# A change to a kernel

A Trainium2 kernel in raw Bass. Each change is traced through the code before it is run; then its result is given, and at the end why.

## The inputs

From the reference program:

~~~python
kernel_name = 'mk_metaformer_d4_conv_nhwc128_r4_5825f9'
~~~

The reference program's inputs, by name, type and shape:

~~~text
x: float32 [32, 16, 16, 32]
L0_conv_w_qkv: float32 [32, 384]
L0_conv_w_out: float32 [128, 32]
L0_conv_b_out: float32 [32]
L0_conv_ln_scale: float32 [32]
L0_ffn_sigma: float32 [16]
L0_ffn_phi: float32 [1024, 16]
L0_ffn_M_u: float32 [4, 3, 32, 32]
L0_ffn_M_phi_plus: float32 [4, 16, 32, 32]
L0_ffn_M_phi_minus: float32 [4, 16, 32, 32]
L0_ffn_log_weights: float32 [4]
L0_ffn_gumbel: float32 [4]
L1_conv_Wa1: float32 [32, 16]
L1_conv_ba1: float32 [16]
L1_conv_Wa2: float32 [32, 16]
L1_conv_ba2: float32 [16]
L1_conv_Wb1: float32 [32, 16]
L1_conv_bb1: float32 [16]
L1_conv_Wb2: float32 [32, 16]
L1_conv_bb2: float32 [16]
L1_conv_ln2_g: float32 [16]
L1_conv_ln2_b: float32 [16]
L1_conv_Wg: float32 [32, 32]
L1_conv_bg: float32 [32]
L1_conv_Wz: float32 [16, 32]
L1_conv_bz: float32 [32]
L1_ffn_W: float32 [32, 32]
L1_ffn_V: float32 [32, 32]
L1_ffn_gamma: float32 [32]
L1_ffn_beta: float32 [32]
L2_conv_W: float32 [9, 32, 32]
L2_ffn_gate_w: float32 [16, 32]
L2_ffn_gate_b: float32 [16]
L2_ffn_weight1: float32 [16, 33, 128]
L2_ffn_weight2: float32 [16, 129, 32]
L3_conv_W: float32 [9, 32, 32]
L3_ffn_W: float32 [32, 32]
L3_ffn_V: float32 [32, 32]
L3_ffn_gamma: float32 [32]
L3_ffn_beta: float32 [32]
~~~

## The kernel

This version passes the check below. Parts that the changes do not touch are left out, as marked.

~~~python
import math
from contextlib import ExitStack
import numpy as np
import concourse.bass as bass
from concourse import mybir
F32 = mybir.dt.float32
I32 = mybir.dt.int32
ALU = mybir.AluOpType
ACT = mybir.ActivationFunctionType
AX = mybir.AxisListType.X
P = 128
B, H, W, C = 32, 16, 16, 32
T = H * W
NQ = P // C
G = B // NQ
NT = T // NQ
CH = 4
BANK = G * T // CH
# ... lines 19 to 22 left out
FRACS = 4
AR = 3
CT = 16
E, HID, TOPK = 16, 128, 8
# ... lines 27 to 33 stand in the diff
FILT_FROM = 5
BUSY_DRAIN = 1
ACT_BD, ACT_BD_FIRST = 3, 2
RES = 8
# ... lines 38 to 45 left out
TRI_ORDER = [2, 3, 0, 1]
DFT_BANKS = [6, 7, 0, 1, 2, 5, 3, 7]
FILTER_ROWS = [(at + to, rows) for at in (0, 64)
               for to, rows in ((0, slice(0, KF)), (KF, slice(64, 64 + AR)), (KF + AR, slice(KF + AR, 64)))]
# ... lines 50 to 53 left out
CONSTS = [("centre", P), ("mean32", P), ("ident", P), ("quarter", P), ("ones", 1), ("par16", 8)]
# ... lines 55 to 57 left out
W_LATE = [("wa", P), ("wb", P), ("wg", P), ("ab_bias", 4 * CT), ("bg", 1), ("wz", 8 * C), ("wz_rows", P), ("g2", 1),
# ... lines 59 to 64 left out
def fourier():
# ... lines 66 to 69 left out
    near = np.concatenate([cos, -inner, inner, middle], axis=1)
    parts = {"near": near, "far": near * np.tile((-1.0) ** np.arange(FREQ), 4),
             "tok": np.concatenate([cos, np.where(first, flip[:, None], -sin)], axis=1),
             "back": np.concatenate([np.where(first[:, None], 1.0, 2.0) * cos.T,
                                     np.where(first[:, None], flip, -2.0 * sin.T)], axis=1) / T}
    return np.concatenate([parts[n] for n, _ in W_FFT], axis=1).astype(np.float32)
def build(nc, force_steps=False, **d):
    x, out = d["x"], d["out"]
    with ExitStack() as ctx:
# ... lines 79 to 85 left out
        xn = sb("xn", [P, G * T])
        xnQ = xn[:, :].rearrange("p (g t) -> p g t", g=G)
# ... lines 88 to 90 left out
        rs = sb("rs", [P, 2, BANK])
# ... lines 92 to 99 left out
        bank = ctx.enter_context(nc.psum_tensor("bank", [P, 8, BANK], F32))
# ... lines 101 to 108 left out
        centre = c_["centre"]
# ... lines 110 to 156 left out
        wz_rows, b2 = c_["wz_rows"][0:CT, :], c_["b2"][0:CT, :]
        bz2 = sb("bz2", [P, 1])
# ... lines 159 to 167 left out
        def S(name):
            if name not in s:
                s[name] = sem(name)
            return s[name]
# ... lines 172 to 177 left out
        def flat(a, j):
            return a[:, j * BANK:(j + 1) * BANK]
        xQf = xQ[:, :, :].rearrange("p g t -> p (g t)")
        xRf = xR[:, :, :].rearrange("p t b -> p (t b)")
        LN_TRI, LN_RNN = 3, 4
        def grid_cols(a, k):
            return a.rearrange("p (n j) -> p n j", j=W)[:, :, 4 * k:4 * k + 4]
        LN_EPS = [LN_CONV, LN_TOK, LN_TOK, LN_CONV, LN_TOK, LN_CONV, LN_TOK, LN_CONV, LN_TOK]
        def ln_at(k):
            return CH * k - (3 if k > 2 else 0)
        def norm_of(i):
            return i // CH if i < ln_at(2) + 1 else (i + 3) // CH
        def var_bank(i):
            return [2, 4, 6, 4, 6, 6, 6, 6, 6][norm_of(i)] + i % 2
# ... lines 192 to 198 stand in the diff
            pe.wait_ge(S("ln_squared"), i + 1)
            if i >= 2:
                pe.wait_ge(S("ln_logged"), i - 1)
            pe.matmul(bank[:, var_bank(i), :], mean32, sq[:, i % 2, :], start=True, stop=True)\
                .then_inc(S("ln_var"), 1)
        def ln_pe(pe, k, src, ready, centre_of=ln_centre):
            ready(0)
            centre_of(pe, ln_at(k), src(0))
            for j in range(CH):
# ... lines 208 to 210 left out
                ln_spread(pe, ln_at(k) + j)
        def ln_centre_r(pe, i, src):
            q = i - ln_at(norm_of(i))
            for r in range(NQ):
                last = pe.matmul(bank[C * r:C * r + C, q, :], centre[:, C * q:C * q + C], src[:, :, r:T:NQ],
                                 start=True, stop=True)
            last.then_inc(S("ln_centred"), 1)
        def ln_pe_r(pe, k, src, ready):
# ... lines 219 to 223 left out
            def centre_of(pe, i, s):
                q = i - ln_at(norm_of(i))
                if q >= STRIP_Q:
                    ln_centre(pe, i, strips[:, q - STRIP_Q, :])
# ... lines 228 to 230 left out
        def centre_images(pe, k, j):
            for q in range(STRIP_Q):
                for r in range(NQ):
                    last = pe.matmul(bank[C * r:C * r + C, q, 2 * TC * j:2 * TC * j + 2 * TC],
                                     centre[:, C * q:C * q + C], xQ[:, 2 * j:2 * j + 2, r:T:NQ], start=True, stop=True)
                if j == CH - 1:
                    last.then_inc(S("ln_centred"), 1)
        def ln_pe_images(pe, k):
            def centre_strip(q):
                pe.wait_ge(S("strips"), NQ_STRIPS * R_NORMS.index(k) + q - STRIP_Q + 1)
                ln_centre(pe, ln_at(k) + q, strips[:, q - STRIP_Q, :])
            ln_spread(pe, ln_at(k))
            centre_strip(2)
            ln_spread(pe, ln_at(k) + 1)
            centre_strip(3)
            ln_spread(pe, ln_at(k) + 2)
            ln_spread(pe, ln_at(k) + 3)
# ... lines 248 to 254 left out
        def centre_tok(pe, j):
            for g in (2 * j, 2 * j + 1):
                for h in range(2):
                    at_ = 2 * (g % 2) + h
                    last = pe.matmul(bank[:, j, at_ * P:at_ * P + P], xQ[:, g, HT * h:HT * h + HT], centre,
                                     start=True, stop=True)
            last.then_inc(S("tok_centred"), 1)
        def centre_rows(pe):
            for q in range(NQ):
                for r in range(NQ):
                    last = pe.matmul(bank[C * r:C * r + C, CH, q * P:q * P + P], centre[:, C * q:C * q + C],
                                     xQ[:, :, r:TC:NQ], start=True, stop=True)
            last.then_inc(S("ln_centred"), 1)
        def ln_apply_r(dve, q, i):
            dve.tensor_tensor(xn[:, :].rearrange("p (n q g) -> p q g n", g=G, q=NQ)[:, q], by_batch(bank[:, q, :]),
                              by_batch(rs[:, i % 2, :]), ALU.mult).then_inc(S("ln_applied"), 1)
        def ln_square(act, i):
            act.wait_ge(S("ln_centred"), i + 1)
            if i >= 2:
                act.wait_ge(S("ln_var"), i - 1)
            act.activation(sq[:, i % 2, :], bank[:, centre_bank(i), :], ACT.Square).then_inc(S("ln_squared"), 1)
        def ln_rstd(act, i):
# ... lines 277 to 279 left out
            act.activation(lnv[:, i % 2, :], bank[:, var_bank(i), :], ACT.Ln, bias=LN_EPS[norm_of(i)])\
                .then_inc(S("ln_logged"), 1)
            act.wait_ge(S("ln_logged"), i + 1)
            if i >= 2:
                act.wait_ge(S("ln_applied"), i - 1)
            act.activation(rs[:, i % 2, :], lnv[:, i % 2, :], ACT.Exp, scale=-0.5).then_inc(S("ln_rstd"), 1)
# ... lines 286 to 291 left out
        def ln_dve(dve, k, apply=None):
            for j in range(CH):
                i = ln_at(k) + j
                dve.wait_ge(S("ln_rstd"), i + 1)
                if apply is None:
                    dve.tensor_tensor(flat(xn, j), bank[:, j, :], rs[:, i % 2, :], ALU.mult)\
                        .then_inc(S("ln_applied"), 1)
# ... lines 299 to 324 left out
        a_bd = cut(64 * 8 * 16).rearrange("p (m g i) -> p m g i", m=64, g=8)
        ab_pre = cut(2048)
# ... lines 327 to 332 left out
        b_s = cut(2048).rearrange("p (m h) -> p m h", h=2 * W)
        zc = cut(1024)
        gate = cut(2048)
        zq = ab_pre[:, 0:1024]
# ... lines 337 to 343 stand in the diff
        z_ = cut(G * T).rearrange("p (h r n g) -> p h r n g", h=2, r=RES, g=HALF)
        y_old = cut(PASS * G).rearrange("p (h n g) -> p h n g", h=2, g=HALF)
        moved = cut(2)
        yT = cut(2 * G * PASS).rearrange("p (k g c) -> p k g c", k=2, g=G)
# ... lines 348 to 365 left out
        ln_src = {0: lambda j: chunkQ(xQ, j), LN_RNN: lambda j: grid_cols(xQf, j)}
# ... lines 367 to 381 left out
        FIRST_OUT, LAST_OUT = slice(LAST_RES + 1, RES), slice(0, LAST_RES + 1)
# ... lines 383 to 394 left out
        def load_x(engine, half, qs):
            gs = slice(G // 2 * half, G // 2 * half + G // 2)
# ... lines 397 to 430 left out
        def _(pool):
            n = [0]
            def link(ins):
                n[0] += 1
                ins.then_inc(S("pool_step"), 1)
                pool.wait_ge(S("pool_step"), n[0])
# ... lines 437 to 440 left out
            def q_normalise(u):
                pool.wait_ge(S("q_weight"), u + 1)
                link(pool.tensor_tensor(qn[:, u % QN, :], qe[:, u % 2, :], qn[:, u % QN, :], ALU.mult))
                pool.sem_inc(S("q_norm"), 1)
            pool.wait_ge(S("sig4"), 1)
            link(pool.tensor_scalar(phi_cols[:, 0:T:2], phi_cols[:, 0:T:2], sig4[:, :], None, ALU.mult))
            link(pool.tensor_scalar(phi_cols[:, 1:T:2], phi_cols[:, 1:T:2], odd_sig4[:, :], None, ALU.mult))
            pool.sem_inc(S("phi_cols"), 1)
            for u in range(U):
                q_normalise(u)
                if u < FRACS - 1:
                    pool.wait_ge(S("wm_scaled"), u + 2)
                    m = wm_raw[:, u + 1, :]
                    link(pool.tensor_tensor(m, m, wm_raw[:, u, :], ALU.add))
# ... lines 455 to 460 left out
            def add_states(i):
# ... lines 462 to 464 left out
                with pool.If(by_steps != 0):
                    pool.wait_ge(S("y_final"), i + 1)
                    for r in range(RES):
# ... lines 468 to 474 stand in the diff
            def guess(i):
                for h in range(2):
                    link(pool.memset(y_[:, h, RES - 1, 1:PASS + 1, :], 0.5))
# ... lines 478 to 484 left out
        def _(pe):
            mm = pe.matmul
            def full(ps, lhsT, rhs):
                return mm(ps, lhsT, rhs, start=True, stop=True)
# ... lines 489 to 495 left out
            def centre_x(j):
                pe.wait_ge(S("xq_in"), j + 1)
                ln_centre(pe, j, ln_src[0](j))
            centre_x(0)
            centre_x(1)
            ln_spread(pe, 0)
            centre_x(2)
            ln_spread(pe, 1)
            centre_x(3)
            def filters(m):
# ... lines 506 to 511 left out
                two = [slice(64 * half, 64 * half + 64) for half in range(2)]
# ... lines 513 to 532 left out
            def filter_spectra():
                pe.wait_ge(S("w_fft_in"), 16)
                pe.wait_ge(S("phi_t"), 1)
                mm(bank[:, 4, :], phi_t[:, 0, :], f_far, start=True, stop=False)
                mm(bank[:, 4, :], phi_t[:, 1, :], f_near, start=False, stop=True)
# ... lines 538 to 540 left out
            def attn_proj(u):
                j, q = divmod(u, NQ)
                pe.wait_ge(S("ln_applied"), j + 1)
                if u >= 1:
                    pe.wait_ge(S("k_exp"), u)
                full(bank[:, 0, :], wk[:, q, :], flat(xn, j)).then_inc(S("k_ps"), 1)
                if u == 0:
                    ln_spread(pe, 2)
                    ln_spread(pe, 3)
                    pe.wait_ge(S("ln_logged"), 3)
                    pe.wait_ge(S("wvo"), 1)
            def attn_q_v(u):
# ... lines 553 to 555 left out
                full(bank[:, 2, :], wq[:, q, :], flat(xn, j)).then_inc(S("q_ps"), 1)
# ... lines 557 to 676 left out
            def way_back(y, at, gs, k, ts):
                n = ts.stop - ts.start
                for g in gs:
                    for r in range(2):
                        for q in range(NQ):
                            last = mm(bank[C * q:C * q + C, k, (g - at) * n:(g - at) * n + n], y[:, r, :, NQ * g + q],
                                      f_back[:, r, ts], start=(r == 0), stop=(r == 1))
                last.then_inc(S("back_f"), 1)
            pe.wait_ge(S("ln_applied"), ln_at(2) + 1)
# ... lines 686 to 688 left out
            frequencies(0, slice(0, P), w_fr[0])
            segment(2, 8, 16).then_inc(S("stu_ps"), 1)
            pe.wait_ge(S("y_f"), 4)
            way_back(y_f, 0, range(0, 4), 0, slice(0, HT))
            way_back(y_f, 4, range(4, 8), 1, slice(0, HT))
            pe.wait_ge(S("stu_rows"), 1)
            frequencies(4, slice(0, 2 * C), w_fr[1])
# ... lines 696 to 701 left out
            def centre_tri(p):
                pe.wait_ge(S("x_stu"), max(1, p))
                ln_centre(pe, ln_at(LN_TRI) + p, tokens(xQ, TRI_ORDER[p]))
# ... lines 705 to 707 left out
            way_back(y_f2, 0, range(G), 1, slice(T // 4, T // 2))
            ln_spread(pe, ln_at(LN_TRI))
            centre_tri(2)
            ln_spread(pe, ln_at(LN_TRI) + 1)
            def a_columns(ms):
                for m in ms:
                    pe.wait_ge(S("ln_applied"), ln_at(LN_TRI) + TRI_ORDER.index(m // 4) + 1)
# ... lines 715 to 721 left out
            ln_spread(pe, ln_at(LN_TRI) + 2)
            a_columns(range(12, 16))
            ln_spread(pe, ln_at(LN_TRI) + 3)
            a_columns(range(0, 4))
            keep_busy(BUSY_TRI[0], 6)
# ... lines 727 to 732 left out
            for j in range(CH):
                last = full(bank[:, j, :], wg, flat(xm, j))
            last.then_inc(S("gate_ps"), 1)
            pe.wait_ge(S("b_pre"), 1)
            keep_busy(BUSY_TRI[1], 6)
            pe.wait_ge(S("a_bd"), 2)
            pe.wait_ge(S("b_s"), 1)
            pe.wait_ge(S("b_zero"), 1)
            for m in range(64):
                at, part = m // 8, m % 8 // 2
                last = mm(bank[C * part:C * part + C, 4 + at // 4, (at % 4) * P:(at % 4 + 1) * P], b_s[:, m, :],
# ... lines 744 to 763 stand in the diff
                for q in range(NQ):
                    last = full(bank[C * q:C * q + C, jj // 4, (jj % 4) * P:(jj % 4 + 1) * P], wz[:, jj % 8, :],
                                zT[:, (2 * q + jj // 8) * P:(2 * q + jj // 8 + 1) * P])
                if jj % 4 == 3:
                    last.then_inc(S("tri_ps"), 1)
# ... lines 769 to 786 stand in the diff
                keep_busy(BUSY_BN[0], 7)
                pe.wait_ge(S("bn_mean_in"), i + 1)
                full(bank[:, 4, 0:1], quarter, mv[:, 0:1]).then_inc(S("bn_mean"), 1)
                keep_busy(BUSY_BN[1], 7)
# ... lines 791 to 795 left out
                def drive(s, h):
                    mm(place(s, h), ident, z_[:, h, s % RES, :, :], start=True, stop=False)
# ... lines 798 to 802 left out
                for s_ in range(STEPS):
                    for h in range(2):
                        if s_ > 0:
                            pe.wait_ge(S(f"step_y{i}{h}"), s_)
                        mm(place(s_, h), rvt[i], before(h, s_ % RES), start=False, stop=True)\
# ... lines 808 to 818 left out
                with pe.If(by_steps != 0):
                    with pe.Fori(0, PASS) as n8:
                        for r in range(RES):
                            mm(bank[:, 6 + r % 2, 0:G], ident, z_[:, :, r, bass.ds(n8, 1), :], start=True, stop=False)
                            pe.wait_ge(S(f"y_step{i}"), n8 * RES + (r + 1))
                            y_at = y_[:, :, RES - 1, bass.ds(n8, 1), :] if r == 0 else y_[:, :, r - 1, bass.ds(n8 + 1, 1), :]
                            mm(bank[:, 6 + r % 2, 0:G], rvt[i], y_at, start=False, stop=True).then_inc(S(f"v_step{i}"), 1)
                    if i == 1:
                        pe.wait_ge(S("y_step1"), T + 1)
                        for r in range(RES):
                            if r >= 1:
                                pe.wait_ge(S("rows_again"), r)
                            for g in range(G):
                                to = bank[0:PASS, 4 + g // HALF, (g % HALF) * P:(g % HALF + 1) * P]
                                mm(to, y_[:, g // HALF, r, 1:PASS + 1, g % HALF], ident, start=True, stop=False)
                                last = mm(to, xQ[:, g, r:T:RES], ident, start=False, stop=True)
# ... lines 835 to 837 left out
            def scan(i, k):
# ... lines 839 to 845 left out
                keep_busy(BUSY_SCAN, 4)
# ... lines 847 to 853 left out
                def centre_next(j):
                    pe.wait_ge(S("x_back"), CH * i + j + 1)
                    ln_centre(pe, ln_at(k + 1) + j, tokens(xQ, j))
                for h in range(1, H):
                    pe.wait_ge(S("row_done"), H * i + h)
                    for w in range(3):
                        last = mm(bank[:, 4 + h % 2, 0:P], band[i][:, w, :], carry[:, h - 1, w:w + 4, :],
# ... lines 861 to 884 left out
            def experts():
                pe.wait_ge(S("ln_applied"), ln_at(7))
# ... lines 887 to 892 left out
                pe.wait_ge(S("ln_applied"), ln_at(7))
# ... lines 894 to 944 left out
        def _(act):
            n = [0]
            def link(ins):
                n[0] += 1
                ins.then_inc(S("act_step"), 1)
                act.wait_ge(S("act_step"), n[0])
            def lnexp():
                act.preload_act_table_set("natural_log_exp_and_others")
# ... lines 953 to 978 left out
            def a_k(u):
# ... lines 980 to 982 left out
                for g in range(2):
                    last = act.activation(kE[:, u % 2, g * T:(g + 1) * T], bank[:, 0, g * T:(g + 1) * T], ACT.Exp,
                                          bias=nkm[:, 2 * u + g:2 * u + g + 1],
                                          accum_out=kz[:, 2 * u + g:2 * u + g + 1])
                last.then_inc(S("k_exp"), 1)
            def a_v(u):
# ... lines 989 to 991 left out
                act.activation(vo[:, u % 2, :], bank[:, 1, :], ACT.Copy).then_inc(S("v_sb"), 1)
            def a_q(u):
# ... lines 994 to 996 left out
                act.activation(qe[:, u % 2, :], qb[:, u % 2, :], ACT.Exp).then_inc(S("q_exp"), 1)
            def a_kn(u):
# ... lines 999 to 1001 left out
                act.activation(kN[:, u % 2, :], bank[:, 3, :], ACT.Copy).then_inc(S("k_rows"), 1)
            def a_y(j):
                act.wait_ge(S("attn_ps"), j + 1)
                act.activation(flat(yb, j), bank[:, 7, :], ACT.Identity, bias=bout).then_inc(S("attn_y"), 1)
# ... lines 1006 to 1014 left out
            for i in range(U + 3):
# ... lines 1016 to 1026 left out
                if i == FILT_FROM - 2:
                    act.wait_ge(S("phi_t_ps"), 1)
                    act.activation(phi_t, bank[:, 4, 0:T].rearrange("p (k n) -> p k n", k=2), ACT.Copy).then_inc(S("phi_t"), 1)
# ... lines 1030 to 1049 left out
            def tok_square(j):
# ... lines 1051 to 1053 left out
                act.activation(sq_t[:, j % 2, :], bank[:, j, :], ACT.Square).then_inc(S("tok_squared"), 1)
            def tok_rstd(j):
                act.wait_ge(S("tok_sum"), j + 1)
                js = slice(16 * j, 16 * j + 16)
                link(act.activation(tst[:, 1, js], tst[:, 0, js], ACT.Ln, bias=LN_TOK, scale=1.0 / C))
                act.activation(tst[:, 2, js], tst[:, 1, js], ACT.Exp, scale=-0.5).then_inc(S("tok_rstd"), 1)
            def keep_spectrum(g):
                act.wait_ge(S("x_f_ps"), g + 1)
                act.activation(x_f[:, g, :, :], bank[:, DFT_BANKS[g], :].rearrange("p (q f) -> p q f", q=NQ), ACT.Copy).then_inc(S("x_f_act"), 1)
# ... lines 1063 to 1082 left out
            act.activation(r_stu, bank[:, 6, :], ACT.Copy).then_inc(S("stu_rows"), 1)
            tri = ln_at(LN_TRI)
# ... lines 1085 to 1097 left out
            def blocks_of_a(gs):
                for g in gs:
                    ins = act.activation(a_bd[:, :, g, :], a_s.rearrange("p (m i) -> p m i", i=16), ACT.Copy,
                                         scale=par16[:, g:g + 1])
# ... lines 1102 to 1106 left out
            for par in range(2):
                last = act.activation(b_s[:, par::2, W * par:W * par + W],
                                      b_in[:, :].rearrange("p (h m) -> p m h", h=16)[:, par::2, :], ACT.Sigmoid)
            last.then_inc(S("b_s"), 1)
# ... lines 1111 to 1127 stand in the diff
                link(act.activation(rst[:, 5:6], bank[:, 5, 0:1], ACT.Ln, bias=LN_TOK))
                act.activation(rst[:, 6:7], rst[:, 5:6], ACT.Exp, scale=-0.5).then_inc(S("bn_rstd"), 1)
                sigmoids()
                for s_ in range(STEPS):
# ... lines 1132 to 1142 left out
                with act.If(by_steps != 0):
# ... lines 1144 to 1152 left out
                    if i == 1:
                        act.wait_ge(S("stored"), 16 * NQ)
                        for r in range(RES):
                            act.wait_ge(S("sums_again"), r + 1)
                            for h in range(2):
                                for q in range(NQ):
                                    last = act.activation(
                                        xN[C * q:C * q + C, HALF * h:HALF * h + HALF, r, :],
                                        bank[0:PASS, 4 + h, :].rearrange("p (g m) -> p g m", g=HALF)[:, :, C * q:C * q + C],
                                        ACT.Copy)
# ... lines 1163 to 1173 left out
            lnexp()
            ln_act(act, 5)
            ln_rows(6)
            def expert_exp(j):
                act.wait_ge(S("moe_max"), j // 2 + 1)
                act.activation(ex[:, j, :], bank[:, 4 + j // 2, (j % 2) * T:(j % 2 + 1) * T], ACT.Exp,
                               bias=mo[:, 52 + j:53 + j], accum_out=mo[:, 4 + j:5 + j]).then_inc(S("moe_exp"), 1)
            def expert_share(j):
                act.wait_ge(S("moe_exp"), j + 1)
                act.wait_ge(S("moe_sum"), j + 1)
                act.activation(ex[:, j, :], ex[:, j, :], ACT.Copy, scale=mo[:, 8 + j:9 + j]).then_inc(S("moe_share"), 1)
# ... lines 1185 to 1193 left out
            act.activation(xtok.rearrange("p g h n -> p (g h n)"), bank[:, 0:4, :].rearrange("p k n -> p (k n)"), ACT.Copy).then_inc(S("xtok"), 1)
            act.wait_ge(S("pmt_ps"), 1)
            act.activation(pmt[:, 0:2].rearrange("p j h n -> p (j h n)"), bank[:, 6, :], ACT.Copy).then_inc(S("pmt"), 1)
            act.preload_act_table_set("gelu_and_others")
            act.wait_ge(S("pool_ps"), 1)
            for q in range(2):
                for par in range(2):
                    last = act.activation(pooled_to(q, par), pooled_of(q, par), ACT.Copy)
# ... lines 1202 to 1211 left out
        def _(dve):
            n = [0]
            def link(ins):
                n[0] += 1
                ins.then_inc(S("dve_step"), 1)
                dve.wait_ge(S("dve_step"), n[0])
# ... lines 1218 to 1223 left out
            def apply_x(j):
                dve.wait_ge(S("ln_rstd"), j + 1)
                dve.tensor_tensor(flat(xn, j), bank[:, centre_bank(j), :], rs[:, j % 2, :], ALU.mult)\
                    .then_inc(S("ln_applied"), 1)
# ... lines 1228 to 1232 left out
            def fraction_weights():
# ... lines 1234 to 1243 left out
                dve.tensor_tensor(fw[:, 7, :], fw[:, 6, :], fw[:, 3, :], ALU.add).then_inc(S("fw_done"), 1)
            apply_x(0)
            def v_k(u):
                dve.wait_ge(S("k_ps"), u + 1)
                dve.tensor_reduce(out=nkm[:, 2 * u:2 * u + 2],
                                  in_=bank[:, 0, :].rearrange("p (g t) -> p g t", g=2),
                                  axis=AX, op=ALU.max, negate=True).then_inc(S("k_max"), 1)
            def v_q(u):
                dve.wait_ge(S("q_ps"), u + 1)
                link(dve.tensor_reduce(out=qm[:, u % 2, :], in_=bank[:, 2, :].rearrange("p (k r) -> p k r", r=32),
                                       axis=AX, op=ALU.max, negate=True, apply_transpose=True))
# ... lines 1255 to 1258 left out
                dve.tensor_tensor(qb[:, u % 2, :], bank[:, 2, :], qb[:, u % 2, :], ALU.add).then_inc(S("q_shift"), 1)
            def v_qw(u):
                dve.wait_ge(S("q_exp"), u + 1)
                link(dve.tensor_reduce(out=qz[:, u % 2, :], in_=qe[:, u % 2, :].rearrange("p (k r) -> p k r", r=32),
                                       axis=AX, op=ALU.add, apply_transpose=True))
# ... lines 1264 to 1269 left out
            def v_ctx(u):
# ... lines 1271 to 1275 left out
                dve.tensor_tensor(cwt[:, u % (2 * NQ), :, :], bank[:, 6, 0:2 * C].rearrange("p (g c) -> p g c", g=2), rz,
                                  ALU.mult).then_inc(S("ctx_sb"), 1)
# ... lines 1278 to 1294 left out
            def attn_apply(j, i):
                dve.tensor_tensor(flat(xn, j), bank[:, j, :], rs[:, i % 2, :], ALU.mult).then_inc(S("ln_applied"), 1)
                dve.wait_ge(S("ln_applied"), i + 1)
                dve.scalar_tensor_tensor(out=flat(xQf, j), in0=flat(xn, j), scalar=lnsc,
                                         in1=flat(xQf, j), op0=ALU.mult, op1=ALU.add).then_inc(S("x_attn"), 1)
            def tok_sum(j):
                dve.wait_ge(S("tok_squared"), j + 1)
                dve.tensor_reduce(out=tst[:, 0, 16 * j:16 * j + 16], in_=sq_t[:, j % 2, :].rearrange("p (m c) -> p m c", c=C),
                                  axis=AX, op=ALU.add).then_inc(S("tok_sum"), 1)
            def tok_apply(j):
                dve.wait_ge(S("tok_rstd"), j + 1)
                r_ = tst[:, 2, 16 * j:16 * j + 16].rearrange("p (m o) -> p m o", o=1).to_broadcast([P, 16, C])
                dve.tensor_tensor(x_tok[:, 2 * j:2 * j + 2, :, :].rearrange("p g h (q c) -> p (g h q) c", c=C),
                                  bank[:, j, :].rearrange("p (m c) -> p m c", c=C), r_, ALU.mult).then_inc(S("x_tok"), 1)
# ... lines 1309 to 1311 left out
            def rows_apply():
                i = ln_at(2)
                dve.wait_ge(S("ln_rstd"), i + 1)
                dve.tensor_tensor(xn[:, 0:BANK].rearrange("p (n q g) -> p q g n", q=NQ, g=G),
                                  bank[:, CH, :].rearrange("p (q g n) -> p q g n", q=NQ, g=G),
                                  rs[:, i % 2, :].rearrange("p (q g n) -> p q g n", q=NQ, g=G), ALU.mult)\
                    .then_inc(S("ln_applied"), 1)
# ... lines 1319 to 1332 left out
            def turn_products(i, y):
                dve.wait_ge(S("y_f_ps"), i + 1)
                y_in = bank[:, 4 * i:4 * i + 4, :].rearrange("p k n -> p (k n)").rearrange("p (n r e) -> p r e n", r=2, e=C)
                for k in range(4):
                    es = slice(C // 2 * (k % 2), C // 2 * (k % 2) + C // 2)
                    dve.transpose(y[:, k // 2, es, :], y_in[:, k // 2, es, :]).then_inc(S("y_f"), 1)
            turn_products(0, y_f)
            for half in range(2):
                dve.wait_ge(S("back_f"), half + 1)
                late = xQ[:, 4 * half:4 * half + 4, HT:T]
                last = dve.tensor_tensor(late, bank[:, half, :].rearrange("p (g t) -> p g t", g=4), late, ALU.add)
# ... lines 1344 to 1347 left out
            dve.tensor_tensor(x0, bank[:, 0, :].rearrange("p (r n g) -> p g n r", r=NQ, g=G), x0, ALU.add)\
                .then_inc(S("x_stu"), 1)
            dve.wait_ge(S("back_f"), 3)
            dve.tensor_tensor(tokens(xQ, 1), by_batch(bank[:, 1, :]), tokens(xQ, 1), ALU.add).then_inc(S("x_stu"), 1)
            def twice(j, i):
                h4 = xnH[:, 4 * j:4 * j + 4, :, :].rearrange("p h g w -> p g h w")
                for out_ in (xm.rearrange("p (w g h) -> p g h w", w=W, g=G)[:, :, 4 * j:4 * j + 4, :], h4):
                    last = dve.tensor_tensor(out_, bank[:, j, :].rearrange("p (g h w) -> p g h w", g=G, w=W),
                                             rs[:, i % 2, :].rearrange("p (g h w) -> p g h w", g=G, w=W), ALU.mult)
                last.then_inc(S("ln_applied"), 1)
            def normalise(p):
                dve.wait_ge(S("ln_rstd"), ln_at(LN_TRI) + p + 1)
                twice(TRI_ORDER[p], ln_at(LN_TRI) + p)
# ... lines 1361 to 1363 left out
            pre4 = ab_pre.rearrange("p (m n) -> p m n", n=2 * CT)
            def add_ab_bias(k, half):
                dve.wait_ge(S("ab_ps"), 2 * k + (half if k else 1 - half) + 1)
                first = 4 * k + 2 * half
                return dve.tensor_tensor(pre4[:, 32 * half:32 * half + 32, :],
                                         bank[:, first:first + 2, :].rearrange("p k (m n) -> p (k m) n", n=2 * CT),
                                         ab_bias[:, k:k + 1, :].to_broadcast([P, 32, 2 * CT]), ALU.add)
# ... lines 1371 to 1373 left out
            for k in range(2):
# ... lines 1375 to 1380 left out
                dve.tensor_tensor((b_in if k else a_in).rearrange("p (m c) -> p m c", c=CT), pre4[:, :, 0:CT], pre4[:, :, CT:2 * CT],
                                  ALU.mult).then_inc(S(["a_in", "b_in"][k]), 1)
            dve.wait_ge(S("a_s"), 1)
            for g in range(ACT_BD, 8):
# ... lines 1385 to 1420 stand in the diff
                dve.wait_ge(S("wx_ps"), CH * i + j + 1)
# ... lines 1422 to 1429 stand in the diff
                for j in range([2, 1][i], CH):
                    statistics(i, j)
                dve.bn_aggr(out=mv[:, :], in_=bst[:, :, :]).then_inc(S("bn_mean_in"), 1)
                dve.wait_ge(S("bn_mean_in"), i + 1)
                dve.wait_ge(S("bn_mean"), i + 1)
                link(dve.tensor_tensor(rst[:, 1:2], mv[:, 0:1], bank[:, 4, 0:1], ALU.subtract))
                dve.scalar_tensor_tensor(out=rst[:, 2:3], in0=rst[:, 1:2], scalar=rst[:, 1:2], in1=mv[:, 1:2],
                                         op0=ALU.mult, op1=ALU.add).then_inc(S("bn_var_in"), 1)
                link(dve.tensor_copy(rst[:, 0:1], bank[:, 4, 0:1]))
                dve.wait_ge(S("bn_rstd"), i + 1)
                link(dve.tensor_tensor(rst[:, 7:8], rst[:, 6:7], rgam[i], ALU.mult))
                link(dve.scalar_tensor_tensor(out=rst[:, 9:10], in0=rst[:, 7:8], scalar=rst[:, 0:1], in1=rbet[i],
                                              op0=ALU.mult, op1=ALU.subtract))
                for r in range(RES):
                    for h in range(2):
                        if i == 0:
                            wx_r = bank[:, r // 4:CH:2, :].rearrange("p k (g n w) -> p n k g w", g=G, w=4)[:, :, :, HALF * h:HALF * h + HALF, r % 4]
                            z_r = z_[:, h, r, :, :].rearrange("p (n k) g -> p n k g", k=2)
                        else:
                            wx_r = bank[:, 0:CH, :].rearrange("p k (g n r) -> p k n g r", g=G, r=RES)[:, :, :, HALF * h:HALF * h + HALF, r]
# ... lines 1450 to 1455 stand in the diff
                def add_rows(r):
                    for h in range(2):
                        last = dve.transpose(yT[:, r % 2, HALF * h:HALF * h + HALF, :],
                                             y_[:, h, r, 1:PASS + 1, :].rearrange("p n g -> p g n"))
                    link(last)
                    dve.tensor_tensor(xN[:, :, r, :], xN[:, :, r, :], yT[:, r % 2, :, :], ALU.add).then_inc(S("x_early"), 1)
                def add_state(r):
                    if i == 0:
                        dve.tensor_tensor(*state_sum(i, r), ALU.add).then_inc(S("x_early"), 1)
# ... lines 1465 to 1476 left out
                link(dve.tensor_reduce(out=moved[:, 0:1], in_=y_old.rearrange("p h n g -> p (h n g)"), axis=AX, op=ALU.max,
# ... lines 1478 to 1486 left out
            def scan(i, k):
# ... lines 1488 to 1494 left out
                dve.wait_ge(S("ln_applied"), ln_at(k + 1))
                dve.tensor_copy(carry[:, 0, 1:5, :], xn[:, 0:P].rearrange("p (w b) -> p w b", b=B)).then_inc(S("row_done"), 1)
                def add_back(j):
                    dve.wait_ge(S("back_ps"), CH * i + j + 1)
                    xo, xi = (tokens(a, j).rearrange("p g (n r) -> p g n r", r=NQ) for a in (xQ, [xsQ, xQ][i]))
                    dve.tensor_tensor(xo, bank[:, j, :].rearrange("p (r n g) -> p g n r", r=NQ, g=G), xi, ALU.add)\
                        .then_inc(S("x_back"), 1)
                def normalise(j):
                    n = ln_at(k + 1) + j
                    dve.wait_ge(S("ln_rstd"), n + 1)
                    dve.tensor_tensor([tokens(xmQ, j), by_batch(flat(xm, j))][i], by_batch(bank[:, j, :]),
                                      by_batch(rs[:, n % 2, :]), ALU.mult)\
                        .then_inc(S("ln_applied"), 1)
                for h in range(1, H):
                    dve.wait_ge(S("row_ps"), (H - 1) * i + h)
                    dve.scalar_tensor_tensor(out=carry[:, h, 1:5, :],
                                             in0=bank[:, 4 + h % 2, 0:P].rearrange("p (w b) -> p w b", b=B), scalar=0.0,
                                             in1=xn[:, h * P:(h + 1) * P].rearrange("p (w b) -> p w b", b=B),
                                             op0=ALU.max, op1=ALU.add).then_inc(S("row_done"), 1)
# ... lines 1514 to 1523 left out
            def experts():
                for half in range(2):
                    two = slice(2 * half, 2 * half + 2)
                    dve.wait_ge(S("gate_l"), half + 1)
                    link(dve.tensor_reduce(out=mo[:, two], in_=bank[:, 4 + half, :].rearrange("p (j t) -> p j t", j=2),
                                           axis=AX, op=ALU.max, negate=True))
                    dve.scalar_tensor_tensor(out=mo[:, 52 + 2 * half:54 + 2 * half], in0=mo[:, two], scalar=gb,
                                             in1=gb.to_broadcast([P, 2]), op0=ALU.subtract, op1=ALU.add)\
# ... lines 1532 to 1565 left out
                for half in range(2):
                    js = slice(2 * half, 2 * half + 2)
                    dve.tensor_tensor(moD[:, js, :, :],
                                      moB[:, js, :].rearrange("p j (m o) -> p j m o", m=1).to_broadcast([P, 2, 8, C]),
                                      par16.rearrange("p (j m o) -> p j m o", j=1, o=1).to_broadcast([P, 2, 8, C]),
                                      ALU.mult).then_inc(S("eo_bd"), 1)
                for j in range(CH):
                    dve.wait_ge(S("moe_ps"), j + 1)
                    dve.tensor_tensor(flat(xQf, j), flat(xQf, j), bank[:, 4 + j, :], ALU.add).then_inc(S("x_moe"), 1)
# ... lines 1575 to 1660 left out
~~~

## The check

Each version is built for the chip and then run in the instruction-level simulator with its race detector on. The run must end, and the outputs must be finite and agree with the reference within bounds. A version can fail by a data race, a semaphore race, a deadlock, NaN or inf, wrong values, a read of memory that it has not written, or a refusal by the build. The simulator fills memory that was never written with NaN and refuses most reads of bytes that still belong to an earlier tile. The race detector takes semaphore waits and drains, with what follows from them, as order. Queue order serves between TensorE's matmuls and transposes, except in the row-tile case below; on another engine it does not order a compute instruction's write after an earlier compute instruction's read, whatever the distance. It also counts as data races, when nothing orders them, two engines on one PSUM bank and 32-partition quadrant, reads included; two matmuls from different row tiles of one tiling mode into one bank and quadrant; and two Pool instructions in which different Q7 cores both read or both write the same 16 partitions, the cores being counted from each operand's start partition. A wait on an engine's compute instruction covers its earlier compute instructions. Most reads of SBUF or PSUM bytes last written under another tensor's name are refused, padding included.

## Change 1, to the kernel above

~~~diff
--- before.py
+++ after.py
@@ -27,7 +27,7 @@
 TAPS = 9
 LN_CONV, LN_TOK = 1e-6, 1e-5
 BUSY = {2: 2, 3: 6, 4: 1, 5: 1, 7: 0}
-BUSY_ATTN, BUSY_TRI, BUSY_SCAN, BUSY_LOGITS = 4, (2, 2, 6, 1), 3, 2
+BUSY_ATTN, BUSY_TRI, BUSY_SCAN, BUSY_LOGITS = 4, (2, 2, 3, 1), 3, 2
 BUSY_ROW, BUSY_START, BUSY_BACK = 1, 3, 1
 BUSY_EXPERTS = (3, 1, 1, 3)
 WX_EARLY = [1, 2]
@@ -192,7 +192,7 @@
         def centre_bank(i):
             k = norm_of(i)
             j = i - ln_at(k)
-            return {0: CH + j, 2: CH + j, LN_TRI: TRI_ORDER[j]}.get(k, j)
+            return {0: CH + j, 2: CH + j, LN_TRI: TRI_ORDER[j], LN_RNN: (4, 5, 0, 3)[j]}.get(k, j)
         def ln_centre(pe, i, src):
             pe.matmul(bank[:, centre_bank(i), :], centre, src, start=True, stop=True).then_inc(S("ln_centred"), 1)
         def ln_spread(pe, i):
@@ -337,7 +337,7 @@
         zn = ab_pre[:, 1024:2048]
         z_cols = zn
         zT = a_bd.rearrange("p m g i -> p (m g i)")[:, 0:1024]
-        upd = a_bd.rearrange("p m g i -> p (m g i)")[:, 2048:4096]
+        upd = ab_pre
         zst = cut(4 * 64).rearrange("p (k n) -> p k n", k=4)
         at[0] = 0
         y_ = cut(G * RES * (PASS + 1)).rearrange("p (h r n g) -> p h r n g", h=2, r=RES, g=HALF)
@@ -468,7 +468,7 @@
                         pool.tensor_tensor(*state_sum(i, r), ALU.add).then_inc(S(f"x_again{i}"), 1)
                         pool.wait_ge(S(f"x_again{i}"), r + 1)
                 pool.sem_inc(S("x_rnn0"), 1)
-            pool.wait_ge(S("x_tri"), CH)
+            pool.wait_ge(S("tri_upd"), CH)
             link(pool.memset(carry[:, :, 0, :], 0.0))
             link(pool.memset(carry[:, :, 5, :], 0.0))
             pool.sem_inc(S("edges"), 1)
@@ -744,20 +744,30 @@
                           a_bd[:, m, :, :], start=(m % 2 == 0), stop=(m % 2 == 1))
                 if m % 32 == 31:
                     last.then_inc(S("z_cols"), 1)
+            def centre_old(k):
+                mm(bank[:, centre_bank(ln_at(LN_RNN) + k), :], centre, ln_src[LN_RNN](k), start=True, stop=False)
+            def centre_update(k):
+                pe.wait_ge(S("tri_upd"), k + 1)
+                mm(bank[:, centre_bank(ln_at(LN_RNN) + k), :], centre, flat(upd, k), start=False, stop=True)\
+                    .then_inc(S("ln_centred"), 1)
             for m in range(8):
                 pe.wait_ge(S("z_cols_sb"), m // 4 + 1)
                 last = pe.transpose(bank[:, 4 + m // 4, (m % 4) * P:(m % 4 + 1) * P], z_cols[:, m * P:(m + 1) * P], ident)
-            last.then_inc(S("z_ps"), 1)
+                if m % 4 == 3:
+                    last.then_inc(S("z_ps"), 1)
             full(bank[:, 6, 0:1], wz_rows, b2).then_inc(S("bz_ps"), 1)
             keep_busy(BUSY_TRI[2], 7)
-            pe.wait_ge(S("z_n"), 1)
             pe.wait_ge(S("bz2"), 1)
             for m in range(8):
+                pe.wait_ge(S("z_n"), m // 4 + 1)
                 last = pe.transpose(bank[:, 6 + m // 4, (m % 4) * P:(m % 4 + 1) * P], zn[:, m * P:(m + 1) * P],
                                     ident)
-            last.then_inc(S("z_tr"), 1)
+                if m % 4 == 3:
+                    last.then_inc(S("z_tr"), 1)
             keep_busy(BUSY_TRI[3], 4)
-            pe.wait_ge(S("z_t"), 1)
+            centre_old(0)
+            centre_old(1)
+            pe.wait_ge(S("z_t"), 2)
             pe.wait_ge(S("wz_g"), 1)
             pe.wait_ge(S("gate"), 1)
             for jj in range(16):
@@ -769,18 +779,19 @@
             def wx(i, k, j):
                 pe.wait_ge(S("ln_applied"), ln_at(k) + j + 1)
                 full(bank[:, j, :], rwt[i], flat([xn, xm][i], j)).then_inc(S("wx_ps"), 1)
-            def centre_cols(k):
-                pe.wait_ge(S("x_tri"), k + 1)
-                ln_centre(pe, ln_at(LN_RNN) + k, ln_src[LN_RNN](k))
-            centre_cols(0)
-            centre_cols(1)
+            centre_update(0)
+            centre_update(1)
+            centre_old(2)
             ln_spread(pe, ln_at(LN_RNN))
-            centre_cols(2)
+            centre_update(2)
             ln_spread(pe, ln_at(LN_RNN) + 1)
-            centre_cols(3)
+            pe.wait_ge(S("tri_upd"), CH)
+            centre_old(3)
+            centre_update(3)
             ln_spread(pe, ln_at(LN_RNN) + 2)
+            ln_spread(pe, ln_at(LN_RNN) + 3)
+            pe.wait_ge(S("ln_applied"), ln_at(LN_RNN) + 3)
             wx(0, LN_RNN, 0)
-            ln_spread(pe, ln_at(LN_RNN) + 3)
             def rnn(i, k):
                 for j in range(WX_EARLY[i], CH):
                     wx(i, k, j)
@@ -1111,17 +1122,22 @@
             blocks_of_a(range(ACT_BD_FIRST, ACT_BD)).then_inc(S("a_bd"), 1)
             act.wait_ge(S("gate_ps"), 1)
             act.activation(gate[:, :], bank[:, 0:4, :], ACT.Sigmoid, bias=bg).then_inc(S("gate"), 1)
-            lnexp()
             for k in range(2):
                 act.wait_ge(S("z_cols"), k + 1)
                 act.activation(flat(z_cols, k), bank[:, 4 + k, :], ACT.Copy).then_inc(S("z_cols_sb"), 1)
-            act.wait_ge(S("z_c"), 1)
-            act.activation(zq[:, :], zc[:, :], ACT.Square).then_inc(S("z_sq"), 1)
-            act.wait_ge(S("z_var"), 1)
-            link(act.activation(zst[:, 2, :], zst[:, 1, :], ACT.Ln, bias=LN_TOK, scale=1.0 / CT))
-            act.activation(zst[:, 3, :], zst[:, 2, :], ACT.Exp, scale=-0.5).then_inc(S("z_rstd"), 1)
-            act.wait_ge(S("z_tr"), 1)
-            act.activation(zT[:, :], bank[:, 6:8, :], ACT.Copy).then_inc(S("z_t"), 1)
+                if k == 0:
+                    lnexp()
+            for k in range(2):
+                act.wait_ge(S("z_c"), k + 1)
+                act.activation(flat(zq, k), flat(zc, k), ACT.Square).then_inc(S("z_sq"), 1)
+            for k in range(2):
+                act.wait_ge(S("z_var"), k + 1)
+                of_half = slice(32 * k, 32 * k + 32)
+                link(act.activation(zst[:, 2, of_half], zst[:, 1, of_half], ACT.Ln, bias=LN_TOK, scale=1.0 / CT))
+                act.activation(zst[:, 3, of_half], zst[:, 2, of_half], ACT.Exp, scale=-0.5).then_inc(S("z_rstd"), 1)
+            for k in range(2):
+                act.wait_ge(S("z_tr"), k + 1)
+                act.activation(flat(zT, k), bank[:, 6 + k, :], ACT.Copy).then_inc(S("z_t"), 1)
             ln_act(act, LN_RNN)
             def rnn(i, k):
                 act.wait_ge(S("bn_var"), i + 1)
@@ -1385,36 +1401,47 @@
                 last = dve.tensor_scalar(a_bd[:, :, g, :], a_s.rearrange("p (m i) -> p m i", i=16),
                                          par16[:, g:g + 1], None, ALU.mult)
             last.then_inc(S("a_bd"), 1)
-            dve.wait_ge(S("z_ps"), 1)
-            zp = bank[:, 4:6, :].rearrange("p k n -> p (k n)").rearrange("p (q c j) -> p q j c", q=NQ, c=CT)
-            z4 = [a.rearrange("p (q j c) -> p q j c", q=NQ, j=16) for a in (zc, zq, zn)]
-            link(dve.tensor_reduce(out=zst[:, 0, :], in_=zp, axis=AX, op=ALU.add))
-            link(dve.tensor_scalar(zst[:, 0, :], zst[:, 0, :], -1.0 / CT, None, ALU.mult))
-            zm = zst[:, 0, :].rearrange("p (q j o) -> p q j o", q=NQ, o=1).to_broadcast([P, NQ, 16, CT])
-            dve.tensor_tensor(z4[0], zp, zm, ALU.add).then_inc(S("z_c"), 1)
+            def by_row(a):
+                return a.rearrange("p (q c j) -> p q j c", q=2, c=CT)
+            def of_rows(a):
+                return a.rearrange("p (q j c) -> p q j c", q=2, c=CT)
+            def spread_rows(a, k):
+                return a[:, 32 * k:32 * k + 32].rearrange("p (q j o) -> p q j o", q=2, o=1).to_broadcast([P, 2, 16, CT])
+            for k in range(2):
+                dve.wait_ge(S("z_ps"), k + 1)
+                zs = zst[:, 0, 32 * k:32 * k + 32]
+                link(dve.tensor_reduce(out=zs, in_=by_row(bank[:, 4 + k, :]), axis=AX, op=ALU.add))
+                link(dve.tensor_scalar(zs, zs, -1.0 / CT, None, ALU.mult))
+                dve.tensor_tensor(of_rows(flat(zc, k)), by_row(bank[:, 4 + k, :]), spread_rows(zst[:, 0, :], k), ALU.add)\
+                    .then_inc(S("z_c"), 1)
             dve.wait_ge(S("bz_ps"), 1)
             dve.tensor_tensor(bz2[:, :], bank[:, 6, 0:1], bz, ALU.add).then_inc(S("bz2"), 1)
+            for k in range(2):
+                dve.wait_ge(S("z_sq"), k + 1)
+                dve.tensor_reduce(out=zst[:, 1, 32 * k:32 * k + 32], in_=of_rows(flat(zq, k)), axis=AX, op=ALU.add)\
+                    .then_inc(S("z_var"), 1)
             dve.tensor_scalar(wz[:, :, :], wz[:, :, :], g2, None, ALU.mult).then_inc(S("wz_g"), 1)
-            dve.wait_ge(S("z_sq"), 1)
-            dve.tensor_reduce(out=zst[:, 1, :], in_=z4[1], axis=AX, op=ALU.add).then_inc(S("z_var"), 1)
-            dve.wait_ge(S("z_rstd"), 1)
-            zr = zst[:, 3, :].rearrange("p (m o) -> p m o", o=1).to_broadcast([P, 64, CT])
-            dve.wait_ge(S("z_c"), 1)
-            dve.tensor_tensor(zn.rearrange("p (m c) -> p m c", c=CT), zc.rearrange("p (m c) -> p m c", c=CT), zr,
-                              ALU.mult).then_inc(S("z_n"), 1)
+            for k in range(2):
+                dve.wait_ge(S("z_rstd"), k + 1)
+                dve.wait_ge(S("z_c"), k + 1)
+                dve.tensor_tensor(of_rows(flat(zn, k)), of_rows(flat(zc, k)), spread_rows(zst[:, 3, :], k), ALU.mult)\
+                    .then_inc(S("z_n"), 1)
             dve.wait_ge(S("gate"), 1)
             dve.wait_ge(S("bz2"), 1)
             def add_triangle(k):
                 dve.wait_ge(S("tri_ps"), k + 1)
+                dve.scalar_tensor_tensor(out=flat(upd, k).rearrange("p (n j) -> p n j", j=4),
+                                         in0=bank[:, k, :].rearrange("p (j n) -> p n j", j=4), scalar=bz2[:, :],
+                                         in1=flat(gate, k).rearrange("p (j n) -> p n j", j=4),
+                                         op0=ALU.add, op1=ALU.mult).then_inc(S("tri_upd"), 1)
+            def add_update(k):
                 xc = grid_cols(xQf, k)
-                link(dve.scalar_tensor_tensor(out=flat(upd, k), in0=bank[:, k, :], scalar=bz2[:, :], in1=flat(gate, k),
-                                              op0=ALU.add, op1=ALU.mult))
-                dve.tensor_tensor(xc, xc, flat(upd, k).rearrange("p (j n) -> p n j", j=4), ALU.add)\
+                dve.tensor_tensor(xc, xc, flat(upd, k).rearrange("p (n j) -> p n j", j=4), ALU.add)\
                     .then_inc(S("x_tri"), 1)
             def normalise_cols(k):
                 n = ln_at(LN_RNN) + k
                 dve.wait_ge(S("ln_rstd"), n + 1)
-                dve.tensor_tensor(flat(xn, k), bank[:, k, :], rs[:, n % 2, :], ALU.mult).then_inc(S("ln_applied"), 1)
+                dve.tensor_tensor(flat(xn, k), bank[:, centre_bank(n), :], rs[:, n % 2, :], ALU.mult).then_inc(S("ln_applied"), 1)
             for k in range(4):
                 add_triangle(k)
             def statistics(i, j):
@@ -1422,8 +1449,8 @@
                 link(dve.bn_stats(out=bst[:, j, :], in_=bank[:, j, :]))
             normalise_cols(0)
             normalise_cols(1)
+            normalise_cols(2)
             statistics(0, 0)
-            normalise_cols(2)
             statistics(0, 1)
             normalise_cols(3)
             def rnn(i, k):
@@ -1450,6 +1477,10 @@
                             z_r = z_[:, h, r, :, :].rearrange("p (k n) g -> p k n g", k=CH)
                         last = dve.tensor_scalar(z_r, wx_r, rst[:, 7:8], rst[:, 9:10], ALU.mult, ALU.subtract)
                     last.then_inc(S("z_in"), 1)
+                if i == 0:
+                    for kk in range(CH):
+                        add_update(kk)
+                    dve.wait_ge(S("x_tri"), CH)
                 if i == 1:
                     for g in range(G):
                         link(dve.transpose(xN[:, g, :, :], xQ[:, g, :].rearrange("p (r k) -> p k r", k=RES)))
~~~

### Trace

1. Hunks in order.
 - BUSY_TRI[2] goes 6→3 (filler matmuls on bank 7).
 - `centre_bank` for LN_RNN becomes (4, 5, 0, 3).
 - `upd` moves from a_bd columns 2048:4096 to `ab_pre`, which also holds `zq` (0:1024) and `zn`/`z_cols` (1024:2048).
 - Pool waits `tri_upd` instead of `x_tri` before zeroing the carry edges.
 - PE: `z_ps`, `z_tr` signalled per half; centring split into `centre_old` (start) and `centre_update` (stop); wx(0) moved behind a wait on `ln_applied`.
 - ACT: `z_sq`, `z_rstd`, `z_t` per half, and `lnexp()` moved.
 - DVE: z statistics per half, `upd` in (n j) order with `tri_upd`, the xQ addition deferred to after `z_in`, and normalise_cols(2) ahead of statistics(0, 0).

2. Sizes. G=8, T=256, BANK=512. ln_at(4)=13, so norms 13..16 use centre banks 4, 5, 0, 3 and variance banks 7, 6, 7, 6. `ab_pre` has 2048 columns, so flat(upd, 3) is 1536:2048, inside it.

3. z halves. z_cols matmuls m=0..31 fill bank 4, the rest bank 5. ACT copies bank 4+k and raises `z_cols_sb`. Transposes m=0..3 wait for 1 and write bank 4; m=4..7 wait for 2 and write bank 5. Signals fall at m=3 and m=7. The Trainium skill states that matmuls complete in program order, so z_ps=1 means bank 4 is complete. DVE reads bank 4 while PE writes bank 5: different banks.

4. Shapes of a half. 512 = 2·16·16, so "p (q c j)" with q=2 gives the same 256-column groups as q=4 over 1024. Sums are 32 long in zst columns 32k:32k+32. `link` separates reduce, scale and read. `spread_rows` yields [P,2,16,16], equal to the other operands.

5. z semaphore counts. z_c 1, 2 → Square halves, z_sq 1, 2 → DVE reduce, z_var 1, 2 → Ln (linked) and Exp, z_rstd 1, 2 → zn halves, z_n 1, 2 → transposes into banks 6, 7 → z_tr 1, 2 → zT halves, z_t 2. Every waiter has one producer engine. Is there a cycle through `bz2`? PE issues the bz matmul before waiting for it, and DVE needs only z_ps 2 first. No cycle. Bank 6 column 0 is read by DVE before bz2 is raised, and PE waits for that before writing bank 6.

6. Does zn half k overwrite z_cols still being read? DVE has passed z_ps 2, after all z_cols transposes. Closed.

7. `lnexp()` between the Copies: the Trainium skill says that copy is filler in every table set, and the Ln and Exp come after the load.

8. `upd` over zq and zn. flat(upd, 0) covers zq half 0. Its last reader is the DVE reduce that raises z_var; ACT waits z_var before z_rstd, and DVE waited z_rstd 2, so the write is ordered. flat(upd, 2) and (3) cover zn, read by PE transposes. DVE waits tri_ps from later PE instructions. Closed by `dve.wait_ge(S("tri_ps"), k + 1)`.

9. centre_old(0) and (1) in banks 4 and 5. The last DVE readers of those banks are the z_c instructions. PE has passed z_n 2, and the second z_n follows `z_c` 2. The filler on bank 4 precedes them on PE. xQ was complete for the triangle norm: centre_tri waits x_stu to 3, the third printed signal coming with tokens 1. The tri matmuls touch banks 0..3 only, so no start falls in banks 4 or 5 before centre_update. The bits stay set and the second matmul adds.

10. centre_old(2) writes bank 0 after centre_update(1), so tri_upd≥2 and DVE's read of bank 0 is over. centre_old(3) writes bank 3 after an explicit tri_upd 4. Between old(2) and update(2) only variance bank 7 is written. `ln_centred` rises only on the updates, 14..17, matching ln_square.

11. Is the order of elements right? DVE writes upd as (n j) from bank and gate read as "(j n) → n j". grid_cols gives [P,128,4] in n, j order. Both matmuls stream n, j, so the sum is centre applied to x + upd. The deferred add uses the same (n j) view.

12. wx against the centre banks. wx(0) writes bank 0, holding norm 15's centred values. PE waits ln_applied 16, raised by normalise_cols(2), so that read is over. wx(1) and wx(2) use banks 1 and 2, whose triangle reads ended by tri_upd 4. wx(3) writes bank 3 after ln_applied 17. bn_mean writes bank 4 later still.

13. Deadlock in the new order. Spread 15 needs ln_squared 16 and ln_logged 14; spread 16 needs 17 and 15. ACT square 15 needs ln_var 14, square 16 needs ln_var 15; rstd 15 needs ln_applied 14. None needs wx. normalise_cols(2) then frees wx(0), and statistics(0, 0) follows. statistics(0, 1) needs wx(1), whose input is applied already. normalise_cols(3) needs only spread 16. ln_act's interior is left out, but its printed parts fit this.

14. add_update. upd was written by DVE; DVE has since waited bn_mean, and PE had waited tri_upd 4. xQ was read by PE's centre_old before that same bn_mean. `dve.wait_ge(S("x_tri"), CH)` orders later DVE additions to xQ. Pool's stepped branch waits y_final; the intermediate lines and the origin of by_steps are left out.

15. Arena after `at[0] = 0`. y_ is 8·8·33=2112, z_ 2048, y_old 256, moved 2, yT 512: 4930 columns. z_ is written before add_update, so upd had to be outside. With a_bd (8192) preceding ab_pre, those end short of it. If carry (16·6·32=3072) followed directly it would end at 8002, still below 8192. Where carry lies is left out. At tri_upd 4 PE has finished with zT and a_bd, so Pool's writes into that space are ordered.

16. Weighing. No printed line gives a race, cycle or wrong order. The riskiest access is wx(0) overwriting bank 0, closed by `pe.wait_ge(S("ln_applied"), ln_at(LN_RNN) + 3)`. The residual risk is an unseen user of ab_pre's space or of xQ that relied on the earlier x_tri. The forecast is a pass.

Verdict before the run: it passes the check (chance of passing: 85 in 100).

### Result

The version passed the check. It also gave the right result on a Trainium2 chip.

## Why change 1 passed

A near version failed with a data race:

~~~text
PsumBankConflict: PSUM bank conflict (core 0): PE WRITE(bank) and the earlier DVE READ(bank) both use PSUM bank 0, partitions 0-31, and nothing orders them: the earlier instruction is DVE instruction #234 and engine PE is only synchronized with DVE instructions through #233.
[cut]
~~~

From that version to this one (the hunks that bear on the fault; 2 others are left out):

~~~diff
--- before.py
+++ after.py
@@ -193,5 +193,5 @@
             k = norm_of(i)
             j = i - ln_at(k)
-            return {0: CH + j, 2: CH + j, LN_TRI: TRI_ORDER[j]}.get(k, j)
+            return {0: CH + j, 2: CH + j, LN_TRI: TRI_ORDER[j], LN_RNN: (4, 5, 0, 3)[j]}.get(k, j)
         def ln_centre(pe, i, src):
             pe.matmul(bank[:, centre_bank(i), :], centre, src, start=True, stop=True).then_inc(S("ln_centred"), 1)
@@ -745,4 +745,10 @@
                 if m % 32 == 31:
                     last.then_inc(S("z_cols"), 1)
+            def centre_old(k):
+                mm(bank[:, centre_bank(ln_at(LN_RNN) + k), :], centre, ln_src[LN_RNN](k), start=True, stop=False)
+            def centre_update(k):
+                pe.wait_ge(S("tri_upd"), k + 1)
+                mm(bank[:, centre_bank(ln_at(LN_RNN) + k), :], centre, flat(upd, k), start=False, stop=True)\
+                    .then_inc(S("ln_centred"), 1)
             for m in range(8):
                 pe.wait_ge(S("z_cols_sb"), m // 4 + 1)
@@ -760,4 +766,6 @@
                     last.then_inc(S("z_tr"), 1)
             keep_busy(BUSY_TRI[3], 4)
+            centre_old(0)
+            centre_old(1)
             pe.wait_ge(S("z_t"), 2)
             pe.wait_ge(S("wz_g"), 1)
@@ -772,20 +780,17 @@
                 pe.wait_ge(S("ln_applied"), ln_at(k) + j + 1)
                 full(bank[:, j, :], rwt[i], flat([xn, xm][i], j)).then_inc(S("wx_ps"), 1)
-            def centre_cols(k):
-                i = ln_at(LN_RNN) + k
-                if k > 0:
-                    pe.wait_ge(S("tri_upd"), k)
-                mm(bank[:, centre_bank(i), :], centre, ln_src[LN_RNN](k), start=True, stop=False)
-                pe.wait_ge(S("tri_upd"), k + 1)
-                mm(bank[:, centre_bank(i), :], centre, flat(upd, k), start=False, stop=True).then_inc(S("ln_centred"), 1)
-            centre_cols(0)
-            centre_cols(1)
+            centre_update(0)
+            centre_update(1)
+            centre_old(2)
             ln_spread(pe, ln_at(LN_RNN))
-            centre_cols(2)
+            centre_update(2)
             ln_spread(pe, ln_at(LN_RNN) + 1)
-            centre_cols(3)
+            pe.wait_ge(S("tri_upd"), CH)
+            centre_old(3)
+            centre_update(3)
             ln_spread(pe, ln_at(LN_RNN) + 2)
+            ln_spread(pe, ln_at(LN_RNN) + 3)
+            pe.wait_ge(S("ln_applied"), ln_at(LN_RNN) + 3)
             wx(0, LN_RNN, 0)
-            ln_spread(pe, ln_at(LN_RNN) + 3)
             def rnn(i, k):
                 for j in range(WX_EARLY[i], CH):
~~~

The easiest break is `centre_old`, a PE write issued before the triangle update exists. The PSUM page states that two engines on one bank and quadrant at once raise a collision; the stated check counts it as a race unless ordered.

In the near version norm 13 is centred in bank 0. For k=0, `if k > 0` skips the wait, so the `start=True` matmul follows the triangle matmuls at once. Meanwhile DVE's `add_triangle(0)` reads `bank[:, 0, :]`. The message gives PE's write against DVE #234's read of bank 0, with PE ordered only through #233. The message does not name the lines; #234 is likely that read, and #233 likely the last instruction covered by `z_n`.

Here `LN_RNN: (4, 5, 0, 3)[j]` puts the two early centrings in banks 4 and 5. DVE's reads there end before the second `z_n`, which PE has awaited. Bank 0 is first reused by `centre_old(2)`, after `centre_update(1)` has waited for `tri_upd` 2, so its reader is done. Bank 3 is behind `pe.wait_ge(S("tri_upd"), CH)`. Since norm 15 then sits in bank 0, `wx(0, LN_RNN, 0)` waits for `ln_applied` 16.

The trace in hindsight. The forecast was right. Steps 9 and 10 decided it: banks 4 and 5 are free at the early matmuls, and `tri_upd` 2 and 4 guard banks 0 and 3. Step 16 names wx(0) as the riskiest access; its guard is real, but the near run broke at the first centring.

Step 9 is false in "the third printed signal coming with tokens 1": only two `x_stu` increments are printed, and tokens 1 carries the second.

Steps 13, 14 and 15 touch left-out lines: the interior of `ln_act`, Pool's stepped branch, and where `carry` lies. The passing run settles the simulator's doubts about them only for the path it ran; the chip result was also right.

To carry over. When the opening matmul of an accumulation is moved ahead of the wait for its data, check who last read its PSUM bank and which wait before that first write covers that reader; the wait before the second matmul comes too late.
